# A change to a kernel

A Trainium2 kernel in Tile. Each change is traced through the code before it is run; then its result is given, and at the end why.

## The kernel

This version passes the check below. Parts that the changes do not touch are left out, as marked.

~~~python
from contextlib import ExitStack
from itertools import chain
import concourse.bass as bass
import concourse.tile as tile
from concourse import mybir
from concourse.bass import ts
from concourse.masks import make_identity
from concourse._compat import with_exitstack
F32 = mybir.dt.float32
I32 = mybir.dt.int32
AF = mybir.ActivationFunctionType
ALU = mybir.AluOpType
AX = mybir.AxisListType
P = 128
B = 32
EPS = 1e-5
WSCALE = 1.0 / 127.0
@with_exitstack
def kernel_body(
    ctx: ExitStack,
    tc: tile.TileContext,
    x: bass.AP,
# ... lines 23 to 34 left out
    w2: bass.AP,
    b2: bass.AP,
    w_gate: bass.AP,
    w_up: bass.AP,
    w_down: bass.AP,
    out: bass.AP,
):
    nc = tc.nc
    N, T, C = x.shape
    HID = w_gate.shape[0]
    NT = T // P
    NF = C // P
    NH = HID // P
    NB = P // B
    LEAD = 8
    NS = 2
    PLAIN = 12
    PREPARE = 12 * 1024
    INVERT = 26 * 1024
    INVERT_FIRST = 15 * 1024
    const = ctx.enter_context(tc.tile_pool(name="const", bufs=1))
    ident = const.tile([P, P], F32)
    make_identity(nc, ident)
    half = const.tile([P, NS * NT], F32)
    nc.gpsimd.memset(half, 0.5)
    neghalf = const.tile([P, 2 * NT], F32)
    nc.gpsimd.memset(neghalf, -0.5)
    def zeros(shape, name):
        t = const.tile(shape, F32, name=name)
        nc.gpsimd.memset(t, 0.0)
        return t
    xparts = [zeros([P, NT, 3, B], f"xparts{i}") for i in range(NS)]
    wparts = [zeros([P, NT, 2, B], f"wparts{i}") for i in range(NS)]
    yfull = [zeros([P, NT, P], f"yfull{i}") for i in range(NS)]
    wk = ctx.enter_context(tc.tile_pool(name="wk", bufs=2))
    small = ctx.enter_context(tc.tile_pool(name="small", bufs=4))
    dram = ctx.enter_context(tc.tile_pool(name="dram", bufs=2, space=bass.MemoryType.DRAM))
    ps_a = ctx.enter_context(tc.tile_pool(name="ps_a", bufs=3, space=bass.MemoryType.PSUM))
    ps_x = ctx.enter_context(tc.tile_pool(name="ps_x", bufs=1, space=bass.MemoryType.PSUM))
    ps_f = ctx.enter_context(tc.tile_pool(name="ps_f", bufs=4, space=bass.MemoryType.PSUM))
    class Columns:
        def __init__(self, n):
            self.nq = P // (n * NT * NB)
            self.nc = B // self.nq
            self.unit = const.tile([P, self.nc, B], F32, name=f"unit{n}")
            first = small.tile([B, self.nc, B], F32, tag="unit", name=f"first{n}", bufs=2)
            nc.gpsimd.memset(first, 0.0)
            nc.gpsimd.affine_select(
                out=first, in_=first, pattern=[[-1, self.nc], [1, B]],
                compare_op=ALU.not_equal, fill=1.0, base=0, channel_multiplier=-self.nc,
            )
            row = dram.tile([self.nq, self.nc, B], F32, name=f"row{n}")
            nc.gpsimd.dma_start(row, first[: self.nq])
            nc.gpsimd.dma_start(
                self.unit, row.unsqueeze(0).to_broadcast([P // self.nq, self.nq, self.nc, B])
            )
    columns = Columns(NS)
    def load_x(n, dst):
        nc.sync.dma_start(dst, x[n].rearrange("(c p) d -> p c d", p=P))
    def big(name):
        return wk.tile([P, NT, C], F32, tag="a", name=name, bufs=6)
    def load_a(s):
        if s.a is None:
            s.a = big(f"a_{s.n}")
        load_x(s.n, s.a)
    sides = []
    class Side:
        def __init__(self, gen, weight, cols):
            self.gen, self.rate, self.owed = gen, weight / cols, 0.0
            self.over = False
            sides.append(self)
        def run(self, cols):
            self.owed += cols * self.rate
            while self.owed > 0.0 and not self.over:
                w = next(self.gen, self)
                self.over = w is self
                self.owed -= 1.0 if w is None or self.over else w
        def finish(self):
            for _ in self.gen:
                pass
            self.over = True
            if self in sides:
                sides.remove(self)
    def spend(cols):
        for side in sides:
            side.run(cols)
    def by_feature(src, name, queue):
        t = const.tile([P, src.shape[0] // P], F32, tag=name, name=name)
        queue.dma_start(t, src.rearrange("(c p) -> p c", p=P))
        return t
    def matrix(src, name):
        t = const.tile([P, src.shape[0] // P, src.shape[1]], F32, tag=name, name=name)
        nc.sync.dma_start(t, src.rearrange("(c p) o -> p c o", p=P))
        return t
    GC = 3 * C + 1
    LAST = P - 1
    CUTS = [(C, 2 * C), (0, C), (2 * C, GC)]
    wa = const.tile([P, NF, C], F32, name="wa")
    lT = const.tile([P, NF, C], F32, name="lT")
    rv = const.tile([P, NF, C], F32, name="rv")
    beside = ps_x.tile([P, 2, C], F32, name="beside")
    wl = beside[:, 0, :]
    growing = beside[:, 1, :].rearrange("p (c r) -> p c r", r=B)
    obrow = const.tile([P, C], F32, name="obrow")
    sel = const.tile([1, P], F32, name="sel")
    nc.gpsimd.memset(sel, 0.0)
    nc.gpsimd.memset(sel[:, LAST:P], 1.0)
    class Gates:
        def __init__(self, gw):
            self.gw = gw
            self.gb = wk.tile([1, GC], F32, tag="feat", name="gb", bufs=4)
            self.wlast = wk.tile([P, GC], F32, tag="feat", name="wlast", bufs=4)
            self.wt = [wk.tile([P, GC], F32, tag="dp", name=f"wt{f}") for f in range(NF)]
            self.load(*CUTS[0])
            self.dnb = by_feature(dn_b, "dnb", nc.sync)
            self.dng = by_feature(dn_g, "dng", nc.sync)
            self.glast = const.tile([P, 1], F32, name="glast")
            nc.sync.dma_start(self.glast, dn_g[C - 1 : C].partition_broadcast(P))
            self.put = wk.tile([P, NF, P], F32, tag="rhs", name="put", bufs=4)
            nc.gpsimd.memset(self.put, 0.0)
            nc.gpsimd.tensor_copy(self.put[:, :, LAST:P], self.dnb.unsqueeze(2))
        def load(self, lo_, hi_):
            top = min(hi_, 3 * C)
            for f in range(NF):
                nc.scalar.dma_start(
                    self.gw[f][:, lo_:top], gates_w[f * P : (f + 1) * P, lo_:top]
                )
            nc.scalar.dma_start(self.gb[:, lo_:top], gates_b[lo_:top].unsqueeze(0))
            nc.scalar.dma_start(
                self.wlast[:, lo_:top], gates_w[C - 1, lo_:top].partition_broadcast(P)
            )
            if hi_ > top:
                for f in range(NF):
                    nc.scalar.dma_start(self.gw[f][:, top:hi_], lr_w[f * P : (f + 1) * P, :])
                nc.scalar.dma_start(self.gb[:, top:hi_], lr_b.unsqueeze(0))
                nc.scalar.dma_start(
                    self.wlast[:, top:hi_], lr_w[C - 1].partition_broadcast(P)
                )
        def fold(self, lo_, hi_):
            cut = slice(lo_, hi_)
            pb = ps_f.tile([P, 512], F32, tag="mm", name=f"pbias_{lo_}")
            pb = pb[:, : hi_ - lo_]
            for f in range(NF):
                nc.tensor.matmul(
                    pb, lhsT=self.put[:, f, :], rhs=self.gw[f][:, cut],
                    start=(f == 0), stop=False,
                )
# ... lines 182 to 191 left out
            nc.vector.tensor_tensor(
                self.wt[NF - 1][:, cut], self.wt[NF - 1][:, cut], pb, ALU.add
            )
        def keys(self):
            self.fold(*CUTS[0])
            for f in range(NF):
                nc.scalar.copy(wa[:, f, :], self.wt[f][:, C : 2 * C])
        def scratch(self, name):
            self.rooms += 1
            return self.room[:, self.rooms - 1]
        def turned(self, lo_, name):
            dst = self.scratch(name)
            for o in range(NF):
                pt = ps_f.tile([P, 512], F32, tag="mm", name=f"p{name}_{o}")
                for f in range(NF):
                    nc.tensor.transpose(
                        pt[:, ts(f, P)], self.wt[f][:, lo_ + o * P : lo_ + (o + 1) * P], ident
                    )
                nc.scalar.copy(dst[:, o, :], pt[:, :C])
            return dst
        def product(self, dst, leftT, right, name):
            pp = ps_f.tile([P, NF, C], F32, tag="mm", name=f"p{name}")
            for m in range(NF):
                for o in range(NF):
                    nc.tensor.matmul(
                        pp[:, m, :], lhsT=leftT[:, o, ts(m, P)], rhs=right[:, o, :],
                        start=(o == 0), stop=(o == NF - 1),
                    )
            nc.scalar.copy(dst, pp)
        def rest(self):
            nc.vector.tensor_scalar(obrow, self.obs, ident[:, LAST:P], None, ALU.mult)
            self.fold(*CUTS[1])
            self.fold(*CUTS[2])
            kT_ = self.turned(C, "wkT")
            qT_ = self.turned(0, "wqT")
            vT_ = self.turned(2 * C, "wvT")
            self.product(lT, kT_, qT_, "lT")
            self.product(rv, vT_, self.ow, "rv")
            ones = wk.tile([P, P], F32, tag="wl", name="ones")
            nc.gpsimd.memset(ones, 1.0)
            spread_ = wk.tile([P, NF, P], F32, tag="rhs", name="spread", bufs=4)
            pl = ps_f.tile([P, C], F32, tag="mm", name="pwl")
            for f in range(NF):
                nc.vector.tensor_scalar(
                    spread_[:, f, :], ident, self.wt[f][:, 3 * C : GC], None, ALU.mult
                )
                nc.tensor.matmul(
                    pl[:, ts(f, P)], lhsT=ones, rhs=spread_[:, f, :], start=True, stop=True
                )
            nc.scalar.copy(wl, pl)
        def load_rest(self):
            self.load(*CUTS[1])
            self.load(*CUTS[2])
            self.room = wk.tile([P, NH, NF, C], F32, tag="hid", name="room")
            self.rooms = 0
            self.ow = self.scratch("ow")
            nc.scalar.dma_start(self.ow, out_w.rearrange("(c p) o -> p c o", p=P))
            self.obs = wk.tile([P, C], F32, tag="rhs", name="obs", bufs=4)
            nc.scalar.dma_start(self.obs, out_b.partition_broadcast(P))
    wgT = const.tile([P, NF, HID], F32, name="wgT")
    wuT = const.tile([P, NF, HID], F32, name="wuT")
    NP = NH // 2
    wdS = const.tile([P, NP, 7, P], F32, name="wdS")
    class Dequant:
        def __init__(self, src, name, tag, bufs, k):
            rows, self.cols = src.shape
            self.name, self.parts = name, []
            for r0 in range(0, rows // P, k):
                m = min(k, rows // P - r0)
                wi = wk.tile([P, m, self.cols], I32, tag=tag, name=f"{name}_i{r0}", bufs=bufs)
                self.parts.append((r0, m, wi))
            self.src = src
        def load(self):
            for r0, m, wi in self.parts:
                nc.sync.dma_start(
                    wi, self.src[r0 * P : (r0 + m) * P].rearrange("(r p) c -> p r c", p=P)
                )
        def scale(self):
            for r0, m, wi in self.parts:
                nc.gpsimd.tensor_scalar(wi.bitcast(F32), wi, WSCALE, None, ALU.mult)
        def turn(self, dst):
            for r0, m, wi in self.parts:
                wf = wi.bitcast(F32)
                for cc in range(self.cols // P):
                    pt = ps_f.tile([P, 512], F32, tag="mm", name=f"{self.name}_t{cc}_{r0}")
                    for r in range(m):
                        nc.tensor.transpose(pt[:, ts(r, P)], wf[:, r, ts(cc, P)], ident)
                    dst(cc, r0, m, pt[:, : m * P])
                    yield
    def whole_rows(dst):
        def put(cc, r0, m, pt):
            nc.scalar.copy(dst[:, cc, r0 * P : (r0 + m) * P], pt)
        return put
    class Combined:
        def __init__(self):
            self.b12 = wk.tile([P, NP, P], F32, tag="p", name="b12")
        def put(self, cc, r0, m, pt):
            j, k = cc // 2, cc % 2
            nc.scalar.copy(wdS[:, j, k, :], pt[:, :P])
            nc.scalar.copy(wdS[:, j, 6, :] if k else self.b12[:, j, :], pt[:, P:])
            if cc == NH - 1:
                b = lambda i: wdS[:, :, i, :]
                minus = lambda o, x, y: nc.gpsimd.tensor_tensor(o, x, y, ALU.subtract)
                minus(b(5), self.b12, b(0))
                minus(b(3), b(6), b(5))
                minus(b(4), b(6), self.b12)
                minus(b(2), b(1), b(3))
    def stats(src, tag):
        st = small.tile([P, NT, nc.vector.BN_STATS_DIM], F32, tag="bnst", name=f"bnst_{tag}")
        mv = small.tile([P, NT, nc.vector.BN_AGGR_DIM], F32, tag="bnmv", name=f"bnmv_{tag}")
        for c in range(NT):
            nc.vector.bn_stats(st[:, c, :], src[:, c, :])
            nc.vector.bn_aggr(mv[:, c, :], st[:, c, :])
            yield
        return mv
    def rsqrt(dst, src):
        nc.gpsimd.tensor_tensor(dst, src, neghalf[:, : src.shape[1]], ALU.pow)
    class Norm:
        def __init__(self, src, tag):
            self.src, self.tag = src, tag
            self.st = small.tile(
                [P, NT, nc.vector.BN_STATS_DIM], F32, tag="bnst", name=f"bnst_{tag}"
            )
            self.mv = small.tile(
                [P, NT, nc.vector.BN_AGGR_DIM], F32, tag="bnmv", name=f"bnmv_{tag}"
            )
        def measure(self, c):
            for i in (c, c + 1):
                nc.vector.bn_stats(self.st[:, i, :], self.src[:, i, :])
            for i in (c, c + 1):
                nc.vector.bn_aggr(self.mv[:, i, :], self.st[:, i, :])
            if c + 2 == NT:
                ve = small.tile([P, NT], F32, tag="ve", name=f"ve_{self.tag}")
                nc.vector.tensor_scalar(ve, self.mv[:, :, 1], EPS, None, ALU.add)
                self.r = small.tile([P, NT], F32, tag="r", name=f"r_{self.tag}")
                rsqrt(self.r, ve)
                nm = small.tile([P, NT], F32, tag="nmn", name=f"nmn_{self.tag}")
                nc.vector.tensor_scalar(nm, self.mv[:, :, 0], -1.0, None, ALU.mult)
                self.mr = small.tile([P, NT], F32, tag="mr", name=f"mr_{self.tag}")
                nc.gpsimd.tensor_tensor(self.mr, nm, self.r, ALU.mult)
        def apply(self, c, dst):
            nc.scalar.activation(
                dst, self.src[:, c, :], AF.Identity,
                bias=self.mr[:, c : c + 1], scale=self.r[:, c : c + 1],
            )
    def grouped(m):
        return m.rearrange("p (g c i) -> p g c i", g=NB, c=NT)
    def natural(m):
        return m.rearrange("p (c g i) -> p g c i", g=NB, c=NT)
    def to_features(src, dst, tag, plain=False):
        for f in range(NF):
            pt = ps_f.tile([P, 512], F32, tag="mm", name=f"tp_{tag}_{f}")
            for c in range(NT):
                nc.tensor.transpose(pt[:, ts(c, P)], src[:, c, ts(f, P)], ident)
            if plain:
                nc.scalar.copy(dst[:, f, :], pt)
            else:
                nc.scalar.copy(grouped(dst[:, f, :]), natural(pt))
        spend(T)
    class Turn:
        def __init__(self, tag):
            self.tag = tag
            self.blocks = wk.tile([P, NF * NB, NT, B], F32, tag="turn", name=f"turn_{tag}")
            self.plain = self.blocks.rearrange("p q c i -> p (q c i)").rearrange(
                "p (c d) -> p c d", c=NT
            )
        def chunk(self, src, c):
            nc.vector.transpose(self.blocks[:, :, c, :], src)
        def send(self):
            self.way = dram.tile(
                [NF * NB, B, NB, P], F32, tag="way", name=f"way_{self.tag}", bufs=4
            )
            for g in range(NB):
                nc.sync.dma_start(
                    self.way[:, :, g, :].rearrange("q i t -> i q t"),
                    self.blocks[g * B : (g + 1) * B].rearrange("i q c t -> i q (c t)"),
                )
        def fetch(self, dst):
            nc.sync.dma_start(dst, self.way.rearrange("(f q) i g t -> (q i) f (g t)", f=NF))
    def spread(m):
        return m.unsqueeze(1).to_broadcast([P, NT, P])
    class Seq:
        def __init__(self, n):
            self.n = n
            self.a = None
    def normalized(s):
        n = s.n
        mv = yield from stats(s.a, f"a{n}")
        vv = small.tile([P, 2, NT], F32, tag="vv", name=f"vv_{n}")
        nc.vector.tensor_scalar(vv[:, 0, :], mv[:, :, 1], EPS, None, ALU.add)
        nc.vector.scalar_tensor_tensor(
            out=vv[:, 1, :], in0=vv[:, 0, :], scalar=EPS, in1=mv[:, :, 1],
            op0=ALU.mult, op1=ALU.add,
        )
        rr = small.tile([P, 2, NT], F32, tag="rr", name=f"rr_{n}")
        rsqrt(rr.rearrange("p a t -> p (a t)"), vv.rearrange("p a t -> p (a t)"))
        nm = small.tile([P, NT], F32, tag="nm", name=f"nm_{n}")
        nc.vector.tensor_scalar(nm, mv[:, :, 0], -1.0, None, ALU.mult)
        yield
        left = small.tile([P, NT], F32, tag="left", name=f"left_{n}")
        for c in range(NT):
            nc.scalar.activation(
                s.a[:, c, :], s.a[:, c, :], AF.Identity, bias=nm[:, c : c + 1], scale=1.0,
                accum_out=left[:, c : c + 1],
            )
            yield
        nc.vector.tensor_scalar(left, left, 1.0 / C, None, ALU.mult)
        both = small.tile([P, NT], F32, tag="both", name=f"both_{n}")
        nc.vector.tensor_tensor(both, rr[:, 0, :], rr[:, 1, :], ALU.mult)
        s.r2 = small.tile([P, 2, NT], F32, tag="r2", name=f"r2_{n}", bufs=5)
        nc.vector.tensor_tensor(
            s.r2, vv, both.unsqueeze(1).to_broadcast([P, 2, NT]), ALU.mult
        )
        s.hlast = small.tile([P, NT, 1], F32, tag="hlast", name=f"hlast_{n}", bufs=5)
        for c in range(NT):
            nc.vector.tensor_scalar(
                s.a[:, c, :], s.a[:, c, :], left[:, c : c + 1], rr[:, 0, c : c + 1],
                ALU.subtract, ALU.mult,
            )
            nc.gpsimd.tensor_copy(s.hlast[:, c, :], s.a[:, c, C - 1 : C])
            nc.gpsimd.tensor_copy(s.a[:, c, C - 1 : C], s.r2[:, 1, c : c + 1])
            yield
        if n // NS == 1:
            s.ag = wk.tile([P, NF, T], F32, tag="aT", name=f"ag_{n}")
        else:
            s.ag = wk.tile([P, NF, T], F32, tag="feat", name=f"ag_{n}", bufs=4)
        if n >= 2 * NS:
            t = Turn(f"a{n}")
            for c in range(NT):
                t.chunk(s.a[:, c, :], c)
                yield
            t.send()
            for _ in range(4):
                yield
            t.fetch(s.ag)
        yield
    def rates(s):
        n = s.n
        s.lr = small.tile([P, NT], F32, tag="lr", name=f"lr_{n}", bufs=5)
        for c in range(NT):
            junk = wk.tile([P, C], F32, tag="junk", name=f"jl_{n}_{c}", bufs=1)
            nc.vector.tensor_tensor_reduce(
                out=junk, in0=s.a[:, c, :], in1=wl, scale=1.0, scalar=0.0,
                op0=ALU.mult, op1=ALU.add, accum_out=s.lr[:, c : c + 1],
            )
            yield
        nc.vector.tensor_tensor(s.lr, s.lr, s.r2[:, 0, :], ALU.mult)
        yield
    def to_keys(s):
        to_features(s.a, s.ag, f"a{s.n}", plain=True)
    def keys(s, o):
        n = s.n
        if o == 0:
            s.kT = wk.tile([P, NF, T], F32, tag="ka", name=f"kT_{n}")
        pk = ps_a.tile([P, 512], F32, tag="mm", name=f"pk_{n}_{o}")
# ... lines 447 to 456 left out
    def in_order(s):
        if s.n < 2 * NS:
            s.aT = s.ag
            return
        s.aT = wk.tile([P, NF, T], F32, tag="aT", name=f"aT_{s.n}")
        for f in range(NF):
            nc.scalar.copy(natural(s.aT[:, f, :]), grouped(s.ag[:, f, :]))
    def gram(s, j):
        n = s.n
        if j == 0:
            s.gd = wk.tile([P, NT, P], F32, tag="gd", name=f"gd_{n}", bufs=2)
            s.go = {}
        w = (NT - j) * P
        pg = ps_a.tile([P, 512], F32, tag="mm", name=f"pg_{n}_{j}")
# ... lines 471 to 476 left out
        if j < NT - 1:
            s.go[j] = wk.tile([P, w - P], F32, tag=f"go{j}", name=f"go_{n}_{j}", bufs=2)
            nc.scalar.copy(s.go[j], pg[:, P:w])
        spend(NF * w)
    def give(s, given):
        s.gs = wk.tile([P, NT, 2, B], F32, tag="gs", name=f"gs_{s.n}")
        second = s.gd.rearrange("p b (a h r) -> p b a h r", h=2, r=B)[:, :, :, 1, :]
        nc.scalar.copy(s.gs, second)
        s.gs = s.gs.rearrange("p b a r -> p b (a r)")
        for i in range(NB):
            rows = slice(i * B, (i + 1) * B)
            nc.sync.dma_start(
                given[:, i, : B * B].rearrange("b (r c) -> r b c", c=B), s.gd[rows, :, rows]
            )
    def norms(g, given, seqs):
        ss = small.tile([P, NS, NT], F32, tag="ss", name=f"ss_{g}", bufs=2)
# ... lines 493 to 498 left out
        kn = small.tile([P, NS, NT], F32, tag="kn", name=f"kn_{g}", bufs=2)
        nc.gpsimd.tensor_tensor(
            kn.rearrange("p s t -> p (s t)"), ss.rearrange("p s t -> p (s t)"), half, ALU.pow
        )
        yield 4
        for slot, s in enumerate(seqs):
            s.kn = kn[:, slot, :]
            nc.vector.tensor_tensor(s.kn, s.kn, s.r2[:, 0, :], ALU.mult)
        yield
    def invert(g, given, seqs):
        blocks = wk.tile([P, B, B], F32, tag="blocks", name=f"blocks_{g}", bufs=1)
        n, nq, ncol = len(seqs), columns.nq, columns.nc
        nc.sync.dma_start(
            blocks,
            given.rearrange("s b i e -> (s b i) e")[:, : B * B].unsqueeze(1).to_broadcast(
                [n * NT * NB, nq, B * B]
            ),
# ... lines 516 to 520 left out
        few = ps_a.tile([P, 4, P], F32, tag="mm", name=f"few_{g}")
# ... lines 522 to 524 left out
        nc.vector.tensor_tensor(
            blocks, blocks, ndi.unsqueeze(2).to_broadcast([P, B, B]), ALU.mult
        )
        work = lambda name: wk.tile([P, ncol, 2, B], F32, tag="xt", name=f"{name}_{g}")
# ... lines 529 to 531 left out
        above = ps_a.tile([P, B // 2, B], F32, tag="mm", name=f"above_{g}")
        nc.vector.tensor_tensor(
            above, even, kept.unsqueeze(2).to_broadcast([P, B // 2, B]), ALU.mult
        )
        nc.vector.tensor_tensor(odd, odd, above, ALU.add)
        nc.vector.memset(diag, 1.0)
        nc.vector.memset(under, 0.0)
# ... lines 539 to 542 left out
        else:
            xc = ps_a.tile([P, ncol, B], F32, tag="mm", name="growing_0")
        over = lambda m: m.unsqueeze(1).to_broadcast([P, ncol, B // 2])
        own = work("own").rearrange("p c a r -> p a c r")[:, :, :, : B // 2]
        nc.vector.tensor_tensor(xc[:, :, 0::2], columns.unit[:, :, 0::2], over(di[:, 0::2]), ALU.mult)
        nc.vector.tensor_tensor(own[:, 0], columns.unit[:, :, 0::2], over(di[:, 0::2]), ALU.mult)
        nc.vector.tensor_tensor(own[:, 0], own[:, 0], over(kept), ALU.mult)
        nc.vector.tensor_tensor(xc[:, :, 1::2], columns.unit[:, :, 1::2], over(di[:, 1::2]), ALU.mult)
        nc.vector.tensor_tensor(xc[:, :, 1::2], xc[:, :, 1::2], own[:, 0], ALU.add)
        yield 2 * B
        for i in range(2, B, 2):
            t = work(f"xt_{i}")
            w = i + 2
            nc.vector.tensor_tensor(
                t[:, :, :, :w],
                xc[:, :, :w].unsqueeze(2).to_broadcast([P, ncol, 2, w]),
                blocks[:, i : i + 2, :w].unsqueeze(1).to_broadcast([P, ncol, 2, w]),
                ALU.mult,
            )
            nc.vector.tensor_reduce(
                xc[:, :, i : i + 2], t[:, :, :, :w], axis=AX.X, op=ALU.add
            )
            yield 2 * (B + i)
        done = wk.tile([P, ncol, B], F32, tag="xc", name=f"xc_{g}")
        (nc.scalar.copy if g else nc.vector.tensor_copy)(done, xc)
        found = dram.tile([n, NT, NB, B, B], F32, tag=f"found{n}", name=f"found_{g}")
# ... lines 569 to 572 left out
        for k, s in enumerate(seqs):
            s.yb = wk.tile([P, NT, B], F32, tag="yb", name=f"yb_{s.n}")
            nc.sync.dma_start(s.yb, found[k].rearrange("b i c r -> (i c) b r"))
        for k, s in enumerate(seqs):
            for i in range(NB):
                mine = slice(i * B, (i + 1) * B)
# ... lines 579 to 581 left out
    def merge(s):
# ... lines 583 to 588 left out
        s.rhs = wk.tile([P, C], F32, tag="rhs", name=f"rhs_{n}_0", bufs=4)
        nc.vector.tensor_scalar(s.rhs, s.a[:, 0, :], s.kn[:, 0:1], None, ALU.mult)
        yield
        pw = ps_a.tile([P, NT, 2, B], F32, tag="mm", name=f"pw_{n}_32")
# ... lines 593 to 601 left out
        py = ps_a.tile([P, NT, B], F32, tag="mm", name=f"py_{n}_32")
# ... lines 603 to 611 left out
        pw = ps_a.tile([P, NT, 2, B], F32, tag="mm", name=f"pw_{n}_64")
# ... lines 613 to 617 left out
        wl_ = wk.tile([P, NT, 2 * B], F32, tag="wl", name=f"wl_{n}")
# ... lines 619 to 621 left out
        )
        nc.gpsimd.memset(x[quarter[1], :, 0, :], 0.0)
        yield
        py = ps_a.tile([P, NT, 2 * B], F32, tag="mm", name=f"py_{n}_64")
# ... lines 626 to 632 left out
    def solve(s):
# ... lines 634 to 636 left out
        p_ = wk.tile([P, NT - 1, C], F32, tag="p", name=f"p_{n}")
        s.dp = wk.tile([P, NT, C], F32, tag="dp", name=f"dp_{n}")
        for i in range(NT):
            if i == 0:
                rhs = s.rhs
            else:
                rhs = wk.tile([P, C], F32, tag="rhs", name=f"rhs_{n}_{i}", bufs=4)
                pr = ps_a.tile([P, C], F32, tag="mm", name=f"pr_{n}_{i}")
# ... lines 645 to 654 left out
            pu = ps_a.tile([P, C], F32, tag="mm", name=f"pu_{n}_{i}")
# ... lines 656 to 660 left out
    def contract(s, lhs, rhs, nk, name):
        s.pp = ps_a.tile([P, NF, C], F32, tag="mm", name=f"p{name}_{s.n}")
        for o in range(NF):
            for c in range(nk):
                nc.tensor.matmul(
                    s.pp[:, o, :], lhsT=lhs[:, c, ts(o, P)], rhs=rhs[:, c, :],
                    start=(c == 0), stop=(c == nk - 1),
                )
            spend(nk * C)
            yield
    def gather(s):
        yield from contract(s, s.dp, s.a, NT, "f")
        s.fT = wk.tile([P, NF, C], F32, tag="fz", name=f"fT_{s.n}", bufs=4)
        nc.scalar.copy(s.fT, s.pp)
        nc.gpsimd.tensor_copy(s.a[:, :, C - 1 : C], s.hlast)
    def through_values(s):
        yield from contract(s, s.fT, rv, NF, "z")
        s.z = wk.tile([P, NF, C], F32, tag="fz", name=f"z_{s.n}", bufs=4)
        nc.scalar.copy(s.z, s.pp)
    def through_keys(s):
        yield from contract(s, lT, s.z, NF, "m")
        s.m = wk.tile([P, NF, C], F32, tag="fz", name=f"m_{s.n}", bufs=4)
        nc.scalar.copy(s.m[:, : NF - 1, :], s.pp[:, : NF - 1, :])
        nc.vector.tensor_tensor(s.m[:, NF - 1, :], s.pp[:, NF - 1, :], obrow, ALU.add)
    class Project:
        def __init__(self, ps, acc, srcT, w, nk, tag, factor=None):
            self.ps, self.acc, self.srcT, self.w, self.nk, self.tag = ps, acc, srcT, w, nk, tag
            self.factor = factor
        def step(self, c):
            if c % 2 == 0:
                self.po = self.ps.tile([P, 2, C], F32, tag="mm", name=f"po_{self.tag}_{c}")
            for f in range(self.nk):
                src = self.srcT[f] if isinstance(self.srcT, list) else self.srcT[:, f, :]
                nc.tensor.matmul(
                    self.po[:, c % 2, :], lhsT=src[:, ts(c, P)], rhs=self.w[:, f, :],
                    start=(f == 0), stop=(f == self.nk - 1),
                )
            if self.factor is not None and c % 2 == 1:
                for i in (c - 1, c):
                    nc.vector.scalar_tensor_tensor(
                        out=self.acc[:, i, :], in0=self.po[:, i % 2, :],
                        scalar=self.factor[:, i : i + 1], in1=self.acc[:, i, :],
                        op0=ALU.mult, op1=ALU.add,
                    )
            elif c % 2 == 1:
                both = self.acc[:, c - 1 : c + 1, :]
                nc.vector.tensor_tensor(both, both, self.po, ALU.add)
            spend(self.nk * C)
    def answer(s):
        pr = Project(ps_a, s.a, s.aT, s.m, NF, f"d{s.n}", s.r2[:, 0, :])
        s.norm = Norm(s.a, f"m{s.n}")
        for c in range(NT):
            pr.step(c)
            if c % 2 == 1:
                s.norm.measure(c - 1)
    def by_tensor(s, stage):
        return s.n < NS or (stage == "f" and s.n >= N - NS)
    def normed(s, stage):
        t = Turn(f"{stage}{s.n}")
        s.turn = t
        if by_tensor(s, stage):
            for c in range(NT):
                s.norm.apply(c, t.plain[:, c, :])
            return
        for c in range(NT):
            h = wk.tile([P, C], F32, tag="h", name=f"h_{stage}{s.n}_{c}", bufs=3)
            s.norm.apply(c, h)
            t.chunk(h, c)
        t.send()
    def turned(s, stage):
        s.hT = wk.tile([P, NF, T], F32, tag="feat", name=f"hT_{stage}{s.n}", bufs=4)
        if by_tensor(s, stage):
            to_features(s.turn.plain, s.hT, f"{stage}{s.n}")
        else:
            s.turn.fetch(s.hT)
    def fetch_residual(s):
        s.xt = wk.tile([P, NT, C], F32, tag="x", name=f"x_{s.n}")
        load_x(s.n, s.xt)
        nc.gpsimd.tensor_tensor(
            s.xt, s.xt, b2s.unsqueeze(1).to_broadcast([P, NT, C]), ALU.add
        )
    def residual(s):
        s.acc = s.a
        nc.vector.tensor_tensor(s.acc, s.acc, s.xt, ALU.add)
    def mlp_in(s, o):
        n = s.n
        if o == 0:
            s.act = wk.tile([P, NF, T], F32, tag="ka", name=f"act_{n}")
        pa = ps_f.tile([P, 512], F32, tag="mm", name=f"pa_{n}_{o}")
        for f in range(NF):
            nc.tensor.matmul(
                pa, lhsT=w1s[:, f, ts(o, P)], rhs=s.hT[:, f, :],
                start=(f == 0), stop=(f == NF - 1),
            )
        for c in range(0, NT, NT // 2):
            some = slice(c, c + NT // 2)
            nc.scalar.activation(
                natural(s.act[:, o, :])[:, :, some], grouped(pa)[:, :, some], AF.Relu,
                bias=b1s[:, o : o + 1], scale=1.0,
            )
        spend(NF * 512)
    def mlp_out(s, half_):
        if half_ == 0:
            s.project = Project(ps_f, s.acc, s.act, w2s, NF, f"m{s.n}")
            s.norm = Norm(s.acc, f"f{s.n}")
        for c in (2 * half_, 2 * half_ + 1):
            s.project.step(c)
        s.norm.measure(2 * half_)
    def gated(seqs):
        for s in seqs:
            s.hid = wk.tile([P, NH, T], F32, tag="hid", name=f"hid_{s.n}")
            for o in range(NH):
                g = s.hid[:, o, :]
                for name, w in ("gate", wgT), ("up", wuT):
                    pp = ps_f.tile([P, 512], F32, tag="mm", name=f"p{name}_{s.n}_{o}")
                    for f in range(NF):
                        nc.tensor.matmul(
                            pp, lhsT=w[:, f, ts(o, P)], rhs=s.hT[:, f, :],
                            start=(f == 0), stop=(f == NF - 1),
# ... lines 780 to 787 left out
    class Down:
        def __init__(self, s, half_):
            self.s, self.half = s, half_
            both = s.hid.rearrange("p (j k) (h i t) -> p j k h i t", k=2, i=2, t=P)
            self.A = {(i, k): both[:, :, k, half_, i, :] for i in range(2) for k in range(2)}
            self.acc = s.acc[:, 2 * half_ : 2 * half_ + 2, :]
        def products(self, po, todo):
            for i, block, slot in todo:
                for j in range(NP):
                    nc.tensor.matmul(
                        po[:, i, :], lhsT=self.A[block][:, j, :], rhs=wdS[:, j, slot, :],
                        start=(j == 0), stop=(j == NP - 1),
                    )
                spend(NP * P)
        def plain(self):
            name = f"{self.s.n}_{self.half}"
            po = ps_f.tile([P, 4, P], F32, tag="mm", name=f"po_x_{name}")
            self.products(po, [(0, (0, 0), 0), (1, (0, 1), 1), (2, (1, 1), 2)])
            self.e = wk.tile([P, P], F32, tag="e", name=f"e_{name}", bufs=4)
            nc.scalar.copy(self.e, po[:, 0, :])
            x = wk.tile([P, 2, P], F32, tag="x2", name=f"x2_{name}")
            nc.scalar.copy(x, po[:, 1:3, :])
            first = self.acc[:, :, :P]
            A = self.A
            nc.gpsimd.tensor_tensor(A[1, 0], A[1, 0], A[1, 1], ALU.add)
            nc.gpsimd.tensor_tensor(A[0, 0], A[1, 0], A[0, 0], ALU.subtract)
            nc.gpsimd.tensor_tensor(A[0, 1], A[0, 1], A[0, 0], ALU.subtract)
            nc.gpsimd.tensor_tensor(A[1, 1], A[1, 1], A[0, 0], ALU.subtract)
            nc.gpsimd.tensor_tensor(first, first, x, ALU.add)
        def combined(self):
            name = f"{self.s.n}_{self.half}"
            po = ps_f.tile([P, 4, P], F32, tag="mm", name=f"po_y_{name}")
            self.products(po, [(0, (0, 0), 3), (2, (1, 0), 5), (3, (0, 1), 6), (1, (1, 1), 4)])
            w = wk.tile([P, 3, P], F32, tag="uv", name=f"uv_{name}", bufs=1)
            acc, flat = self.acc, self.acc.rearrange("p c d -> p (c d)")
            twice = lambda m: m.unsqueeze(1).to_broadcast([P, 2, P])
            add = lambda o, x, y: nc.vector.tensor_tensor(o, x, y, ALU.add)
            add(w[:, 0, :], self.e, po[:, 0, :])
            add(w[:, 1:3, :], twice(w[:, 0, :]), twice(po[:, 1, :]))
            add(acc[:, :, P:], acc[:, :, P:], twice(po[:, 2, :]))
            add(acc[:, 0, P:], acc[:, 0, P:], po[:, 3, :])
            nc.gpsimd.tensor_tensor(acc[:, 0, :P], acc[:, 0, :P], self.e, ALU.add)
            nc.gpsimd.tensor_tensor(
                flat[:, P:], flat[:, P:], w.rearrange("p b d -> p (b d)"), ALU.add
            )
        def store(self):
            nc.sync.dma_start(
                out[self.s.n, self.half * 2 * P : (self.half + 1) * 2 * P].rearrange(
                    "(c p) d -> p c d", p=P
                ),
                self.acc,
            )
    def downs(seqs):
        return [Down(s, h) for s in seqs for h in range(NT // 2)]
    n_pairs = N // NS
    pairs = [[Seq(g * NS + i) for i in range(NS)] for g in range(n_pairs)]
    def prepare(seqs):
        for s in seqs:
            yield from normalized(s)
    def solution(seqs):
        gens = [solve(s) for s in seqs]
        while gens:
            for gen in list(gens):
                if next(gen, gens) is gens:
                    gens.remove(gen)
            yield
    def new_given(g):
        return dram.tile([NS, NT, NB, B * B + B], F32, tag="given", name=f"given_{g}")
    def grams(s):
        for j in range(NT):
            gram(s, j)
    def begun(seqs, given):
        gens = norms(seqs[0].n, given, seqs), invert(seqs[0].n, given, seqs)
        for gen in gens[::-1]:
            next(gen)
        return gens
    def middle(old, rest):
        one, two = old
        first = [d.plain for d in rest]
        second = [d.combined for d in rest]
        todo = lambda steps: [step() for step in steps]
        todo(first[:2])
        residual(one)
        todo(first[2:3])
        mlp_in(one, 0)
        mlp_in(one, 1)
        todo(first[3:])
        residual(two)
        mlp_out(one, 0)
        mlp_out(one, 1)
        mlp_in(two, 0)
        mlp_in(two, 1)
        todo(second[:1])
        normed(one, "f")
        mlp_out(two, 0)
        mlp_out(two, 1)
        todo(second[1:2])
        turned(one, "f")
        todo(second[2:3])
        normed(two, "f")
        todo(second[3:])
        return [d.store for d in rest]
    def last_middle(old, rest):
        one, two = old
        residual(one)
        rest[0].combined()
        mlp_in(one, 0)
        mlp_in(one, 1)
        residual(two)
        rest[1].combined()
        mlp_out(one, 0)
        mlp_out(one, 1)
        mlp_in(two, 0)
        mlp_in(two, 1)
        normed(one, "f")
        rest[2].combined()
        mlp_out(two, 0)
        mlp_out(two, 1)
        turned(one, "f")
        normed(two, "f")
        rest[3].combined()
        for d in rest:
            d.store()
    def first_values(seqs, following, norms_, inverse, given):
        one, two = seqs
        for _ in normalized(following[1]):
            pass
        gates.rest()
        for _ in inverse:
            pass
        for _ in norms_:
            pass
        for d, _ in quantized:
            d.scale()
        for s in following:
            to_keys(s)
            for o in range(NF):
                keys(s, o)
            in_order(s)
        pb = ps_f.tile([P, NF], F32, tag="mm", name="pb1")
        for o in range(NF):
            for f in range(NF):
                nc.tensor.matmul(
                    pb[:, o : o + 1], lhsT=w1s[:, f, ts(o, P)], rhs=mnb[:, f : f + 1],
                    start=(f == 0), stop=(f == NF - 1),
                )
        nc.vector.tensor_tensor(b1s, b1s, pb, ALU.add)
        for f in range(NF):
            nc.vector.tensor_scalar(w1s[:, f, :], w1s[:, f, :], mng[:, f : f + 1], None, ALU.mult)
        turns = [d.turn(dst) for d, dst in quantized]
        for turn in turns[:2]:
            for _ in turn:
                pass
        turns = turns[2]
        for s in seqs:
            for _ in rates(s):
                pass
        for _ in solution(seqs):
            next(turns, None)
        for _ in turns:
            pass
        for s in seqs:
            fetch_residual(s)
        whole = lambda gen: [None for _ in gen]
        whole(gather(one))
        whole(gather(two))
        gram(following[0], 0)
        whole(through_values(one))
        gram(following[0], 1)
        whole(through_values(two))
        gram(following[0], 2)
        whole(through_keys(one))
        gram(following[0], 3)
        give(following[0], given[0])
        answer(one)
        whole(through_keys(two))
        normed(one, "m")
        answer(two)
        gram(following[1], 0)
        turned(one, "m")
        gram(following[1], 1)
        normed(two, "m")
        gram(following[1], 2)
        gram(following[1], 3)
        give(following[1], given[1])
        for s in following:
            for _ in rates(s):
                pass
        return begun(following, given)
    def values_phase(seqs, following, prep, given, downs_left):
        one, two = seqs
        for s in seqs:
            fetch_residual(s)
        whole = lambda gen: [None for _ in gen]
        if not following:
            units = iter(downs_left)
            whole(gather(one))
            whole(gather(two))
            whole(through_values(one))
            next(units).plain()
            whole(through_keys(one))
            whole(through_values(two))
            answer(one)
            whole(through_keys(two))
            normed(one, "m")
            next(units).plain()
            turned(one, "m")
            answer(two)
            normed(two, "m")
            next(units).plain()
            next(units).plain()
            turned(two, "m")
            return
        a, b = following
        rest_ = chain(*[rates(s) for s in following])
        some = lambda n: [next(rest_, None) for _ in range(n)]
        whole(gather(one))
        prep.finish()
        some(2)
        whole(gather(two))
        some(2)
        whole(through_values(one))
        keys(a, 0)
        whole(through_values(two))
        keys(a, 1)
        some(3)
        whole(through_keys(one))
        grams(a)
        give(a, given[0])
        whole(through_keys(two))
        answer(one)
        in_order(a)
        keys(b, 0)
        keys(b, 1)
        normed(one, "m")
        answer(two)
        in_order(b)
        some(3)
        grams(b)
        give(b, given[1])
        turned(one, "m")
        sides_ = begun(following, given)
        normed(two, "m")
        some(2)
        return sides_
    with tc.manual_schedule(engines={
        mybir.EngineType.PE, mybir.EngineType.DVE, mybir.EngineType.Activation, mybir.EngineType.SP
    }):
        first = pairs[0]
        gw = [wk.tile([P, GC], F32, tag="a", name=f"gw{f}", bufs=6) for f in range(NF)]
        quantized = [
            (Dequant(w_down, "wd", "hid", 2, 2), Combined().put),
            (Dequant(w_gate, "wg", "turn", 2, 4), whole_rows(wgT)),
            (Dequant(w_up, "wu", "x", 2, 4), whole_rows(wuT)),
        ]
        load_a(first[0])
        gates = Gates(gw)
        load_a(first[1])
        gates.load_rest()
        for s in pairs[1]:
            load_a(s)
        w1s = matrix(w1, "w1s")
        w2s = matrix(w2, "w2s")
        b1s = by_feature(b1, "b1s", nc.scalar)
        mng = by_feature(mn_g, "mng", nc.scalar)
        mnb = by_feature(mn_b, "mnb", nc.scalar)
        b2s = const.tile([P, C], F32, name="b2s")
        nc.scalar.dma_start(b2s, b2.partition_broadcast(P))
        for _ in normalized(first[0]):
            pass
        to_keys(first[0])
        gates.keys()
        for _ in normalized(first[1]):
            pass
        given = new_given(0)
        for i, s in enumerate(first):
            if i:
                to_keys(s)
                for _ in normalized(pairs[1][0]):
                    pass
            for o in range(NF):
                keys(s, o)
            in_order(s)
            grams(s)
            give(s, given[i])
        norms_, inverse = begun(first, given)
        for d, _ in quantized:
            d.load()
        older = old = None
        for g in range(n_pairs):
            new = pairs[g]
            following = pairs[g + 1] if g + 1 < n_pairs else None
            prep = None
            if not old:
                given = new_given(1)
                begun_ = first_values(new, following, norms_, inverse, given)
            else:
                rest = downs(older) if older else []
                turned(old[1], "m")
                kn_side = Side(begun_[0], 10, 16 * 1024)
                inv_side = Side(
                    begun_[1], B * (4 + 3 * B // 2),
                    INVERT if older else INVERT_FIRST,
# ... lines 1091 to 1119 left out
        for i, _ in enumerate(work):
            if i == 5:
                turned(old[1], "f")
            if i in (3 * NH, 3 * NH + 2):
                rest.append(Down(old[0], len(rest)))
                rest[-1].plain()
# ... lines 1126 to 1131 left out
_PARTS = ['x', 'dn_g', 'dn_b', 'gates_w', 'gates_b', 'lr_w', 'lr_b', 'out_w', 'out_b', 'mn_g', 'mn_b', 'w1', 'b1', 'w2', 'b2']
_INS = ['L0_attn_' + p for p in _PARTS] + ['L0_ffn_w_gate', 'L0_ffn_w_up', 'L0_ffn_w_down']
_OUTS = [((32, 512, 256), 'float32')]
def kernel(**inputs):
# ... lines 1136 to 1142 left out
    for name in _INS:
        a = _np.ascontiguousarray(inputs[name])
        arrays[f"in_{name}_dram"] = a
        args.append(nc.dram_tensor(f"in_{name}_dram", a.shape, _mybir.dt.from_np(a.dtype), kind="ExternalInput").ap())
    for i, (shape, dtype) in enumerate(_OUTS):
        dt = _mybir.dt.from_np(_np.dtype(dtype))
        args.append(nc.dram_tensor(f"out_{i}_dram", shape, dt, kind="ExternalOutput").ap())
# ... lines 1150 to 1155 left out
~~~

## The check

Each version is built for the chip and then run in the instruction-level simulator with its race detector on. The run must end, and the outputs must be finite and agree with the reference within bounds. A version can fail by a data race, a semaphore race, a deadlock, NaN or inf, wrong values, a read of memory that it has not written, or a refusal by the build. The simulator fills memory that was never written with NaN and refuses most reads of bytes that still belong to an earlier tile. Tile gives a tile its slot at its first write; tiles of one tag take their slots in the order in which the code first writes them, while other ready work may be reordered; a deadlock over slots is found when the kernel is built. The race detector takes semaphore waits and drains, with what follows from them, as order. Queue order serves between TensorE's matmuls and transposes, except in the row-tile case below; on another engine it does not order a compute instruction's write after an earlier compute instruction's read, whatever the distance. It also counts as data races, when nothing orders them, two engines on one PSUM bank and 32-partition quadrant, reads included; two matmuls from different row tiles of one tiling mode into one bank and quadrant; and two Pool instructions in which different Q7 cores both read or both write the same 16 partitions, the cores being counted from each operand's start partition. A wait on an engine's compute instruction covers its earlier compute instructions. Most reads of SBUF or PSUM bytes last written under another tensor's name are refused, padding included.

## Change 1, to the kernel above

~~~diff
--- before.py
+++ after.py
@@ -253,12 +253,13 @@
     NP = NH // 2
     wdS = const.tile([P, NP, 7, P], F32, name="wdS")
     class Dequant:
-        def __init__(self, src, name, tag, bufs, k):
+        def __init__(self, src, name, place, k):
             rows, self.cols = src.shape
             self.name, self.parts = name, []
             for r0 in range(0, rows // P, k):
                 m = min(k, rows // P - r0)
-                wi = wk.tile([P, m, self.cols], I32, tag=tag, name=f"{name}_i{r0}", bufs=bufs)
+                wi = place[:, r0 * self.cols : (r0 + m) * self.cols]
+                wi = wi.rearrange("p (r c) -> p r c", r=m)
                 self.parts.append((r0, m, wi))
             self.src = src
         def load(self):
@@ -721,27 +722,30 @@
         if by_tensor(s, stage):
             for c in range(NT):
                 s.norm.apply(c, t.plain[:, c, :])
+            if stage == "m":
+                residual(s)
             return
         for c in range(NT):
             h = wk.tile([P, C], F32, tag="h", name=f"h_{stage}{s.n}_{c}", bufs=3)
             s.norm.apply(c, h)
             t.chunk(h, c)
         t.send()
+        if stage == "m":
+            residual(s)
     def turned(s, stage):
         s.hT = wk.tile([P, NF, T], F32, tag="feat", name=f"hT_{stage}{s.n}", bufs=4)
         if by_tensor(s, stage):
             to_features(s.turn.plain, s.hT, f"{stage}{s.n}")
         else:
             s.turn.fetch(s.hT)
-    def fetch_residual(s):
-        s.xt = wk.tile([P, NT, C], F32, tag="x", name=f"x_{s.n}")
-        load_x(s.n, s.xt)
-        nc.gpsimd.tensor_tensor(
-            s.xt, s.xt, b2s.unsqueeze(1).to_broadcast([P, NT, C]), ALU.add
-        )
     def residual(s):
         s.acc = s.a
-        nc.vector.tensor_tensor(s.acc, s.acc, s.xt, ALU.add)
+        nc.gpsimd.dma_start(
+            s.acc, x[s.n].rearrange("(c p) d -> p c d", p=P), accum_op=ALU.add
+        )
+        nc.gpsimd.dma_start(
+            s.acc, b2.unsqueeze(0).unsqueeze(0).to_broadcast([P, NT, C]), accum_op=ALU.add
+        )
     def mlp_in(s, o):
         n = s.n
         if o == 0:
@@ -867,12 +871,10 @@
         second = [d.combined for d in rest]
         todo = lambda steps: [step() for step in steps]
         todo(first[:2])
-        residual(one)
         todo(first[2:3])
         mlp_in(one, 0)
         mlp_in(one, 1)
         todo(first[3:])
-        residual(two)
         mlp_out(one, 0)
         mlp_out(one, 1)
         mlp_in(two, 0)
@@ -889,11 +891,9 @@
         return [d.store for d in rest]
     def last_middle(old, rest):
         one, two = old
-        residual(one)
         rest[0].combined()
         mlp_in(one, 0)
         mlp_in(one, 1)
-        residual(two)
         rest[1].combined()
         mlp_out(one, 0)
         mlp_out(one, 1)
@@ -946,8 +946,6 @@
             next(turns, None)
         for _ in turns:
             pass
-        for s in seqs:
-            fetch_residual(s)
         whole = lambda gen: [None for _ in gen]
         whole(gather(one))
         whole(gather(two))
@@ -976,8 +974,6 @@
         return begun(following, given)
     def values_phase(seqs, following, prep, given, downs_left):
         one, two = seqs
-        for s in seqs:
-            fetch_residual(s)
         whole = lambda gen: [None for _ in gen]
         if not following:
             units = iter(downs_left)
@@ -1035,10 +1031,15 @@
     }):
         first = pairs[0]
         gw = [wk.tile([P, GC], F32, tag="a", name=f"gw{f}", bufs=6) for f in range(NF)]
+        size = NH * C
+        places = [
+            wk.tile([P, 2, size], I32, tag="hid", name="integers"),
+            wk.tile([P, size], I32, tag="whole", name="integers_g", bufs=1),
+        ]
         quantized = [
-            (Dequant(w_down, "wd", "hid", 2, 2), Combined().put),
-            (Dequant(w_gate, "wg", "turn", 2, 4), whole_rows(wgT)),
-            (Dequant(w_up, "wu", "x", 2, 4), whole_rows(wuT)),
+            (Dequant(w_down, "wd", places[0][:, 0], 2), Combined().put),
+            (Dequant(w_gate, "wg", places[1], 4), whole_rows(wgT)),
+            (Dequant(w_up, "wu", places[0][:, 1], 4), whole_rows(wuT)),
         ]
         load_a(first[0])
         gates = Gates(gw)
@@ -1051,8 +1052,6 @@
         b1s = by_feature(b1, "b1s", nc.scalar)
         mng = by_feature(mn_g, "mng", nc.scalar)
         mnb = by_feature(mn_b, "mnb", nc.scalar)
-        b2s = const.tile([P, C], F32, name="b2s")
-        nc.scalar.dma_start(b2s, b2.partition_broadcast(P))
         for _ in normalized(first[0]):
             pass
         to_keys(first[0])
~~~

### Trace

Step 1. The diff, hunk by hunk.
- `Dequant.__init__`: each `wi` changes from its own tile to a sliced and rearranged view of `place`.
- `normed`: with stage "m", `residual(s)` now runs at the end of both branches.
- `fetch_residual` goes, and tag "x" goes with it as far as is printed. `residual` becomes two accumulating `nc.gpsimd.dma_start` calls into `s.acc`, one from `x` and one from `b2`.
- `middle` and `last_middle`: four `residual` calls go.
- `first_values` and `values_phase`: the `fetch_residual` loops go.
- Main block: tile "integers" `[P, 2, size]` in tag "hid", and tile "integers_g" `[P, size]` in new tag "whole" with `bufs=1`.
- `b2s` and its load go.

Step 2. Do the views have the right extents? C is 256, so NF is 2 and `size = NH * C`. For w_down, `put` ends at `cc == NH - 1`, so its columns number HID = NH·128. Its rows number C, so rows // P = 2. With k = 2 there is one part: r0 = 0, m = 2, slice `0 : 2*HID`, which is NH·256, exactly `size`. For w_gate and w_up there are NH row blocks of 256 columns, k = 4. The first part is `0 : 1024`, the next starts at 1024, and the last ends at NH·256, again `size`. The parts are disjoint and cover each plane. `rearrange("p (r c) -> p r c", r=m)` gives the `[P, m, cols]` shape the load, scale and turn lines index. I32 to F32 keeps the width, so `wi.bitcast(F32)` changes neither steps nor counts.

Step 3. Are the integer bytes written before they are read, under one name? `d.load()` runs for all three after `begun(first, given)` and writes every part by `nc.sync.dma_start(wi, ...)`. `d.scale()` in `first_values` rewrites each part in place through a view of the same tile. `turn` then reads `wf[:, r, ts(cc, P)]`. The owner is "integers" or "integers_g" throughout. w_down and w_up share a tile but lie in planes 0 and 1. If dependencies were kept for the whole tile, there would only be extra waits, all pointing backwards in program order.

Step 4. Can tag "hid" run out of slots? Its default is two buffers. First writes come in this order: `room` (the `self.ow` DMA in `load_rest`), "integers" (`d.load`), then each `s.hid`. Before the change w_down also took exactly one tile here, so the count is the same. `room` is last read in `gates.rest()` by the "rv" product and its slot serves the first `s.hid`. "integers" now lives until w_up's turn ends. That is `turns[2]`, drained by `for _ in turns: pass` inside `first_values`, which is called for the first pair, when `old` is still None. `gated` on that pair needs `s.hT` of stage "f", which `middle` produces for `one` in a later trip. The second slot is therefore free without help from anything behind it. "whole" has one tile and one slot. Tag "turn" loses tenants, which removes waits.

Step 5. Does the space grow? "integers" takes 2·NH·256·4 bytes, equal to `room` at NH·NF·C·4 and to `s.hid` at NH·512·4, so the "hid" slots do not widen. "whole" adds NH·1024 bytes. Removed are tag "x" at 2 × 4096 and `b2s` at 1024. HID is not printed. With two w_gate buffers of up to four blocks each, NH = 8 is a guess, for which the sum is +8192 − 9216, a saving. "turn" slots stay at 8·4·32·4 = 4096. The full total cannot be formed from what is printed.

Step 6. Is the accumulating DMA legal? The DMA page of the Trainium skill ties per-element accumulate to SWDGE, issued from GpSimd, and that is the queue used. Source and destination are both float32, and the destination is SBUF. The destination `[P, NT, C]` names each element once, with partitions in dim 0. The b2 source repeats through zero steps, but only the source does. `x` is the function's DRAM argument, indexed as in `load_x`.

Step 7. Are the two accumulates ordered? The same page warns that an accumulate reads its destination and writes it later, losing another write that lands in between, and that a shared queue does not order DMAs. Both calls write the same `s.acc` tile, one after the other in the code. Tile tracks write after write on a tile and generates the semaphores, so the second must wait for the first's completion. Neither is inside `tile_critical`. That closes the lost update.

Step 8. Does the first accumulate disturb earlier readers of `s.a`? In `answer`, the DVE adds the projection into `s.a`, and `measure` reads it by `bn_stats`. In `normed`, `s.norm.apply(c, ...)` reads `self.src[:, c, :]` on ScalarE for c = 0 to 3. `residual(s)` follows all four in program order in both branches, so write-after-read waits cover them. `hlast` was put back into the last column in `gather`, earlier still. The normalisation thus sees the value without x and b2, as before, when the add came later in `middle`.

Step 9. Is `s.acc` bound and complete before use? `mlp_out` builds `Project(ps_f, s.acc, ...)` and `Norm(s.acc, ...)` in `middle` or `last_middle`, after `normed(..., "m")` of the previous trip. The DVE add there waits on the DMA writes. Stage "m" occurs once per sequence in `first_values`, in the `not following` branch, and in the ordinary branch of `values_phase`. No sequence gets x twice or misses it in the printed lines. Stage "f" skips the residual.

Step 10. Can the Pool queue block for ever? The DMA on Pool waits for ScalarE reads that precede it in code. Pool is outside `manual_schedule`, so the scheduler places it after what it depends on. Pool work such as `give`-time copies or `plain` adds may be delayed, but nothing in `apply` needs a later Pool instruction: `self.r` and `self.mr` are produced in `measure`, earlier. No cycle forms.

Step 11. Do removed names remain in use? `b2s`, `s.xt` and `fetch_residual` have no printed use left. Lines 1091 to 1119 and the partly left out functions cannot be checked for them.

Step 12. Weighing. No fault was found. The riskiest access is the second accumulate into `s.acc`, closed by both calls writing the same tracked tile, with Tile inserting the wait. Smaller doubts are a build refusal over the views or the accumulate call, and an unseen space total. The forecast is that the version should pass.

Verdict before the run: it passes the check (chance of passing: 78 in 100).

### Result

The version passed the check.

## Why change 1 passed

A near version deadlocked:

~~~text
DeadlockException: Deadlock detected!
Tile kT_2_624 (needed by I-628, InstTensorCopy from kernel.py::455) is waiting for a slot of tag 'ka' of pool 'wk' (bufs=2); all of that tag's slots are held by wu_i0_124, wu_i4_125.
If the tiles on a line above must be live at the same time, raise bufs= for their tag or give some of them another tag.
  line 1143, in kernel: with _tile.TileContext(nc) as tc:
~~~

From that version to this one:

~~~diff
--- before.py
+++ after.py
@@ -254,10 +254,11 @@
     wdS = const.tile([P, NP, 7, P], F32, name="wdS")
     class Dequant:
-        def __init__(self, src, name, tag, bufs, k):
+        def __init__(self, src, name, place, k):
             rows, self.cols = src.shape
             self.name, self.parts = name, []
             for r0 in range(0, rows // P, k):
                 m = min(k, rows // P - r0)
-                wi = wk.tile([P, m, self.cols], I32, tag=tag, name=f"{name}_i{r0}", bufs=bufs)
+                wi = place[:, r0 * self.cols : (r0 + m) * self.cols]
+                wi = wi.rearrange("p (r c) -> p r c", r=m)
                 self.parts.append((r0, m, wi))
             self.src = src
@@ -1031,8 +1032,13 @@
         first = pairs[0]
         gw = [wk.tile([P, GC], F32, tag="a", name=f"gw{f}", bufs=6) for f in range(NF)]
+        size = NH * C
+        places = [
+            wk.tile([P, 2, size], I32, tag="hid", name="integers"),
+            wk.tile([P, size], I32, tag="whole", name="integers_g", bufs=1),
+        ]
         quantized = [
-            (Dequant(w_down, "wd", "hid", 2, 2), Combined().put),
-            (Dequant(w_gate, "wg", "turn", 2, 4), whole_rows(wgT)),
-            (Dequant(w_up, "wu", "ka", 2, 4), whole_rows(wuT)),
+            (Dequant(w_down, "wd", places[0][:, 0], 2), Combined().put),
+            (Dequant(w_gate, "wg", places[1], 4), whole_rows(wgT)),
+            (Dequant(w_up, "wu", places[0][:, 1], 4), whole_rows(wuT)),
         ]
         load_a(first[0])
~~~

The likeliest break was slot lifetime: the quantized integers are loaded early and read late. `d.load()` follows `begun(first, given)`. The last read of w_up is in `turns[2]`, stepped by `next(turns, None)` during `solution(seqs)` and drained by `for _ in turns`. A tag whose slots w_up fills must have no new tenant before w_up's reads have freed one of them.

The near version put w_up in "ka". Its message says `kT_2_624` waits for a slot of 'ka' (bufs=2), both held by `wu_i0_124` and `wu_i4_125`. `first_values` runs `keys(s, o)` for `following`, which first writes `kT_2`, before `turns` even exists. The slots could be freed only by code that comes after their claimant.

Here `wk.tile([P, 2, size], I32, tag="hid", name="integers")` holds w_up in plane 1, beside w_down. In printed code "hid" is next claimed by `s.hid` in `gated`, which needs stage "f" features. "integers_g" has tag "whole" to itself.

The kernel before the change kept w_up in "x", whose next tenant came from `fetch_residual`, called only after the drain. The deciding rule is from the message: a tile waits until its tag has a free slot.

The trace in hindsight. The forecast was right. Step 4 decided it: "integers" lives until w_up's turn ends, and the next `s.hid` comes later.

Step 10 is false in "`give`-time copies" as Pool work: `give` copies with `nc.scalar.copy` and sends with `nc.sync.dma_start`, so it issues nothing on Pool. The Pool instructions in `measure` and in `plain` stand, and its conclusion does not depend on `give`.

Step 5 guessed NH = 8. Its sum recounts under that guess: 8·1024 = 8192 against 2·4096 + 1024 = 9216. Step 9 and the claim about `gated` leaned on trip code partly left out. The pass settles the build doubts over the views, the accumulate call and the space total in the builder and simulator only; this version was not run on a chip.

To carry over. When a long-lived tile is moved to another pool tag, find the tag's next first write in code order that has no other free slot and check that it comes after the last read of the moved tile, counting every generator stepped in between.
